# Tensor-engine work split between the segment sum and the node layer in the aggregation pipeline

A Trainium2 kernel in raw Bass, reviewed for correctness before it was run.

## The reference

~~~python
import numpy as np
import jax
import jax.numpy as jnp
def _softmax(x, axis=-1):
    return jax.nn.softmax(x, axis=axis)
def _gelu(x):
    return jax.nn.gelu(x, approximate=True)
def _silu(x):
    return jax.nn.silu(x)
def _sigmoid(x):
    return jax.nn.sigmoid(x)
def _layernorm(x, axis=-1, eps=1e-05):
    m = jnp.mean(x, axis=axis, keepdims=True)
    v = jnp.var(x, axis=axis, keepdims=True)
    return (x - m) / jnp.sqrt(v + eps)
def _scatter_add(tgt, idx, src, axis=0):
    return tgt.at[idx].add(src)
def _segment_sum(src, seg, n):
    return jax.ops.segment_sum(src, seg, n)
kernel_name = 'mk_gnn_preln_d1_gnn_r8_450712'
def setup_inputs(seed: int=0):
    np.random.seed(seed)
    _w = jnp.asarray
    def _rec_inputs():
        import jax
        import jax.numpy as jnp
        _gk = jax.random.key(seed)
        x = -0.000202 + 1 * jax.random.normal(jax.random.fold_in(_gk, 1), (12500, 128), jnp.float32)
        src = jax.random.randint(jax.random.fold_in(_gk, 2), (200000,), 0, 12500, jnp.int32)
        dst = jnp.minimum((12500 * jax.random.uniform(jax.random.fold_in(_gk, 3), (200000,)) ** 2.0).astype(jnp.int32), 99999)
        _o = jnp.argsort(dst, stable=True)
        src = src[_o]
        dst = dst[_o]
        edge_attr_4 = -0.0005303 + 1.00001 * jax.random.normal(jax.random.fold_in(_gk, 12), (200000, 4), jnp.float32)
        edge_weight = jax.random.uniform(jax.random.fold_in(_gk, 13), (200000,), jnp.float32, 0.0, 5.99999)
        node_vec1 = jax.random.uniform(jax.random.fold_in(_gk, 14), (12500, 1), jnp.float32, 0.0, 1)
        return (x, src, dst, edge_attr_4, edge_weight, node_vec1)
    x, src, dst, edge_attr_4, edge_weight, node_vec1 = _rec_inputs()
    def _L0_gnn_setup():
        import jax, jax.numpy as jnp
        import numpy as np
        N_NODES = 6250
        N_EDGES = 62500
        MUL = 32
        NUM_RBF = 8
        CUTOFF = 6.0
        def _forward(node_input, node_attr, edge_sh_attr, edge_scalar_distances, edge_src, edge_dst, sc_ws, sc_wv, lin1_ws, lin1_wv, fc_w1, fc_w2, fc_w3, lin2_ws, lin2_wv, alpha_w):
            N = node_input.shape[0]
            dt = node_input.dtype
            d = edge_scalar_distances[:, None]
            freqs = jnp.arange(1, NUM_RBF + 1, dtype=dt) * (jnp.pi / CUTOFF)
            fd = d * freqs
            small = jnp.abs(fd) < 1e-06
            safe_fd = jnp.where(small, jnp.ones_like(fd), fd)
            rbf = jnp.where(small, jnp.ones_like(fd), jnp.sin(safe_fd) / safe_fd)
            cut = (d <= CUTOFF).astype(dt) * (0.5 * (jnp.cos(jnp.pi * d / CUTOFF) + 1.0))
            rbf = cut * rbf
            h = jax.nn.silu(rbf @ fc_w1 / jnp.sqrt(jnp.asarray(NUM_RBF, dt)))
            h = jax.nn.silu(h @ fc_w2 / jnp.sqrt(jnp.asarray(64.0, dt)))
            weight = h @ fc_w3 / jnp.sqrt(jnp.asarray(64.0, dt))
            w00, w01, w10, w11 = jnp.split(weight, 4, axis=1)
            x_s = node_input[:, :MUL]
            x_v = node_input[:, MUL:].reshape(N, MUL, 3)
            a = node_attr
            def fctp(xs, xv, ws, wv, n_in):
                inv = 1.0 / jnp.sqrt(jnp.asarray(n_in, dt))
                s = xs @ ws * a * inv
                v = jnp.einsum('nim,io->nom', xv, wv) * a[:, :, None] * inv
                return (s, v)
            sc_s, sc_v = fctp(x_s, x_v, sc_ws, sc_wv, MUL)
            l1_s, l1_v = fctp(x_s, x_v, lin1_ws, lin1_wv, MUL)
            gs = l1_s[edge_src]
            gv = l1_v[edge_src]
            sh0 = edge_sh_attr[:, 0:1]
            sh1 = edge_sh_attr[:, 1:4]
            o00 = w00 * gs * sh0
            o01 = w01[:, :, None] * gs[:, :, None] * sh1[:, None, :]
            o10 = w10[:, :, None] * gv * sh0[:, :, None]
            o11 = w11 * (jnp.einsum('ecm,em->ec', gv, sh1) / jnp.sqrt(jnp.asarray(3.0, dt)))
            msg_s = jnp.concatenate([o00, o11], axis=1)
            msg_v = jnp.concatenate([o01, o10], axis=1)
            cnt = jax.ops.segment_sum(jnp.ones((edge_dst.shape[0],), dt), edge_dst, num_segments=N)
            cnt = jnp.clip(cnt, 1.0)[:, None]
            agg_s = jax.ops.segment_sum(msg_s, edge_dst, num_segments=N) / cnt
            agg_v = jax.ops.segment_sum(msg_v, edge_dst, num_segments=N) / cnt[:, :, None]
            inv2 = 1.0 / jnp.sqrt(jnp.asarray(2 * MUL, dt))
            l2_s = agg_s @ lin2_ws * a * inv2
            l2_v = jnp.einsum('nim,io->nom', agg_v, lin2_wv) * a[:, :, None] * inv2
            alpha = jnp.tanh(agg_s @ alpha_w * a * inv2)
            out_s = sc_s + alpha * l2_s
            out_v = sc_v + alpha[:, :, None] * l2_v
            return jnp.concatenate([out_s, out_v.reshape(N, 3 * MUL)], axis=1)
        key = jax.random.key(seed)
        ks = jax.random.split(key, 16)
        f = jnp.float32
        return {'node_input': jax.random.normal(ks[0], (N_NODES, 4 * MUL), dtype=f), 'node_attr': jnp.ones((N_NODES, 1), dtype=f), 'edge_sh_attr': jax.random.normal(ks[1], (N_EDGES, 4), dtype=f), 'edge_scalar_distances': jax.random.uniform(ks[2], (N_EDGES,), dtype=f, minval=0.1, maxval=CUTOFF), 'edge_src': jax.random.randint(ks[3], (N_EDGES,), 0, N_NODES, dtype=jnp.int32), 'edge_dst': jax.random.randint(ks[4], (N_EDGES,), 0, N_NODES, dtype=jnp.int32), 'sc_ws': jax.random.normal(ks[5], (MUL, MUL), dtype=f), 'sc_wv': jax.random.normal(ks[6], (MUL, MUL), dtype=f), 'lin1_ws': jax.random.normal(ks[7], (MUL, MUL), dtype=f), 'lin1_wv': jax.random.normal(ks[8], (MUL, MUL), dtype=f), 'fc_w1': jax.random.normal(ks[9], (NUM_RBF, 64), dtype=f), 'fc_w2': jax.random.normal(ks[10], (64, 64), dtype=f), 'fc_w3': jax.random.normal(ks[11], (64, 4 * MUL), dtype=f), 'lin2_ws': jax.random.normal(ks[12], (2 * MUL, MUL), dtype=f), 'lin2_wv': jax.random.normal(ks[13], (2 * MUL, MUL), dtype=f), 'alpha_w': jax.random.normal(ks[14], (2 * MUL, 1), dtype=f) * 0.1}
    _L0_gnn_all = _L0_gnn_setup()
    _L0_gnn_in = {k: v for k, v in _L0_gnn_all.items() if k in ('sc_ws', 'sc_wv', 'lin1_ws', 'lin1_wv', 'fc_w1', 'fc_w2', 'fc_w3', 'lin2_ws', 'lin2_wv', 'alpha_w')}
    del _L0_gnn_all
    return {'x': x, 'src': src, 'dst': dst, 'edge_attr_4': edge_attr_4, 'edge_weight': edge_weight, 'node_vec1': node_vec1, 'L0_gnn_sc_ws': _L0_gnn_in['sc_ws'], 'L0_gnn_sc_wv': _L0_gnn_in['sc_wv'], 'L0_gnn_lin1_ws': _L0_gnn_in['lin1_ws'], 'L0_gnn_lin1_wv': _L0_gnn_in['lin1_wv'], 'L0_gnn_fc_w1': _L0_gnn_in['fc_w1'], 'L0_gnn_fc_w2': _L0_gnn_in['fc_w2'], 'L0_gnn_fc_w3': _L0_gnn_in['fc_w3'], 'L0_gnn_lin2_ws': _L0_gnn_in['lin2_ws'], 'L0_gnn_lin2_wv': _L0_gnn_in['lin2_wv'], 'L0_gnn_alpha_w': _L0_gnn_in['alpha_w']}
def reference(x, src, dst, edge_attr_4, edge_weight, node_vec1, L0_gnn_sc_ws, L0_gnn_sc_wv, L0_gnn_lin1_ws, L0_gnn_lin1_wv, L0_gnn_fc_w1, L0_gnn_fc_w2, L0_gnn_fc_w3, L0_gnn_lin2_ws, L0_gnn_lin2_wv, L0_gnn_alpha_w):
    import jax
    import jax.numpy as jnp
    def _L0_gnn_ref(node_input, node_attr, edge_sh_attr, edge_scalar_distances, edge_src, edge_dst, sc_ws, sc_wv, lin1_ws, lin1_wv, fc_w1, fc_w2, fc_w3, lin2_ws, lin2_wv, alpha_w):
        import jax, jax.numpy as jnp
        import numpy as np
        N_NODES = 6250
        N_EDGES = 62500
        MUL = 32
        NUM_RBF = 8
        CUTOFF = 6.0
        def _forward(node_input, node_attr, edge_sh_attr, edge_scalar_distances, edge_src, edge_dst, sc_ws, sc_wv, lin1_ws, lin1_wv, fc_w1, fc_w2, fc_w3, lin2_ws, lin2_wv, alpha_w):
            N = node_input.shape[0]
            dt = node_input.dtype
            d = edge_scalar_distances[:, None]
            freqs = jnp.arange(1, NUM_RBF + 1, dtype=dt) * (jnp.pi / CUTOFF)
            fd = d * freqs
            small = jnp.abs(fd) < 1e-06
            safe_fd = jnp.where(small, jnp.ones_like(fd), fd)
            rbf = jnp.where(small, jnp.ones_like(fd), jnp.sin(safe_fd) / safe_fd)
            cut = (d <= CUTOFF).astype(dt) * (0.5 * (jnp.cos(jnp.pi * d / CUTOFF) + 1.0))
            rbf = cut * rbf
            h = jax.nn.silu(rbf @ fc_w1 / jnp.sqrt(jnp.asarray(NUM_RBF, dt)))
            h = jax.nn.silu(h @ fc_w2 / jnp.sqrt(jnp.asarray(64.0, dt)))
            weight = h @ fc_w3 / jnp.sqrt(jnp.asarray(64.0, dt))
            w00, w01, w10, w11 = jnp.split(weight, 4, axis=1)
            x_s = node_input[:, :MUL]
            x_v = node_input[:, MUL:].reshape(N, MUL, 3)
            a = node_attr
            def fctp(xs, xv, ws, wv, n_in):
                inv = 1.0 / jnp.sqrt(jnp.asarray(n_in, dt))
                s = xs @ ws * a * inv
                v = jnp.einsum('nim,io->nom', xv, wv) * a[:, :, None] * inv
                return (s, v)
            sc_s, sc_v = fctp(x_s, x_v, sc_ws, sc_wv, MUL)
            l1_s, l1_v = fctp(x_s, x_v, lin1_ws, lin1_wv, MUL)
            gs = l1_s[edge_src]
            gv = l1_v[edge_src]
            sh0 = edge_sh_attr[:, 0:1]
            sh1 = edge_sh_attr[:, 1:4]
            o00 = w00 * gs * sh0
            o01 = w01[:, :, None] * gs[:, :, None] * sh1[:, None, :]
            o10 = w10[:, :, None] * gv * sh0[:, :, None]
            o11 = w11 * (jnp.einsum('ecm,em->ec', gv, sh1) / jnp.sqrt(jnp.asarray(3.0, dt)))
            msg_s = jnp.concatenate([o00, o11], axis=1)
            msg_v = jnp.concatenate([o01, o10], axis=1)
            cnt = jax.ops.segment_sum(jnp.ones((edge_dst.shape[0],), dt), edge_dst, num_segments=N)
            cnt = jnp.clip(cnt, 1.0)[:, None]
            agg_s = jax.ops.segment_sum(msg_s, edge_dst, num_segments=N) / cnt
            agg_v = jax.ops.segment_sum(msg_v, edge_dst, num_segments=N) / cnt[:, :, None]
            inv2 = 1.0 / jnp.sqrt(jnp.asarray(2 * MUL, dt))
            l2_s = agg_s @ lin2_ws * a * inv2
            l2_v = jnp.einsum('nim,io->nom', agg_v, lin2_wv) * a[:, :, None] * inv2
            alpha = jnp.tanh(agg_s @ alpha_w * a * inv2)
            out_s = sc_s + alpha * l2_s
            out_v = sc_v + alpha[:, :, None] * l2_v
            return jnp.concatenate([out_s, out_v.reshape(N, 3 * MUL)], axis=1)
        return _forward(node_input, node_attr, edge_sh_attr, edge_scalar_distances, edge_src, edge_dst, sc_ws, sc_wv, lin1_ws, lin1_wv, fc_w1, fc_w2, fc_w3, lin2_ws, lin2_wv, alpha_w)
    h = jnp.maximum(_layernorm(x, axis=-1), 0.0)
    x = x + _L0_gnn_ref(h, node_vec1, edge_attr_4, edge_weight, src, dst, L0_gnn_sc_ws, L0_gnn_sc_wv, L0_gnn_lin1_ws, L0_gnn_lin1_wv, L0_gnn_fc_w1, L0_gnn_fc_w2, L0_gnn_fc_w3, L0_gnn_lin2_ws, L0_gnn_lin2_wv, L0_gnn_alpha_w)
    return x
_drawn_inputs = setup_inputs
def setup_inputs(seed=0):
    import zlib
    import numpy as np
    out = dict(_drawn_inputs(seed))
    spreads = {}
    factors = {}
    for name, (base, spread) in spreads.items():
        noise = np.random.default_rng([zlib.crc32(name.encode()), seed]).standard_normal(out[name].shape)
        drawn = base * np.exp(spread * noise) if base else spread * noise
        out[name] = jnp.asarray(drawn.astype(out[name].dtype))
    for name, factor in factors.items():
        out[name] = (out[name] * factor).astype(out[name].dtype)
    return out
~~~

## The kernel before

This version passed the check below.

Parts that the change does not touch are left out, as marked.

~~~python
from contextlib import ExitStack
from dataclasses import dataclass
import numpy as np
import concourse.bass as bass
from concourse import mybir
F32 = mybir.dt.float32
I32 = mybir.dt.int32
ALU = mybir.AluOpType
ACT = mybir.ActivationFunctionType
AX_X = mybir.AxisListType.X
P = 128
NODES, DIM = 12500, 128
EDGES = 200000
MUL, RBF, HID = 32, 8, 64
CUTOFF = 6.0
EPS = 1e-5
TILES = 6
GROUP = TILES * P
SLOTS = 4
QUAD = SLOTS * GROUP
ITERS = EDGES // QUAD
assert EDGES - ITERS * QUAD <= GROUP
SEGS = 16
SEG = QUAD // SEGS
UNIT = 2 * SEG
UNITS = QUAD // (2 * UNIT)
EDGES_PAD = (ITERS + 2) * QUAD
GROUPS = (ITERS + 1) * SLOTS
OFFSET = [u * GROUP for u in range(SLOTS)]
PAIRS = TILES // 2
META = 5 * TILES
HALVES = 2
NEAR = P // HALVES
HALF_GROUP = GROUP // HALVES
assert HALF_GROUP == UNIT == PAIRS * P
NO_NODE = 1 << 20
RING = 3
BURSTS = (52, 52, 24)
BATCH = 26
assert sum(BURSTS) == P
NBLK = -(-NODES // P)
NB = 4
STEPS = NBLK // NB
REST = NBLK - STEPS * NB
REST_ROWS = [min(P, NODES - (STEPS * NB + j) * P) for j in range(REST)]
MSG = 8 * MUL
assert REST == 2 and NB == 4
assert STEPS % RING == 0 and (ITERS - 2 - STEPS) % RING == 0
ROUNDS = ((0, 17, 222), (17, 22, 249))
EARLY = ROUNDS[-1][1]
LATE0 = ROUNDS[0][2]
LOOPED = ITERS - 11
TAIL = NBLK - EARLY * NB
assert LOOPED * SLOTS < LATE0 and (LOOPED - STEPS) % RING == 0
ALPHA, COUNT, COLS = 0, DIM + 1, DIM + 2
LAST_ROWS = 112
assert PAIRS * LAST_ROWS >= EDGES - ITERS * QUAD and EDGES - ITERS * QUAD <= HALF_GROUP
WINDOW_STEPS = (9, 14, 19)
WIDEST_STEP = 20
SPAN = 4 * CUTOFF
TINY = 2e-5 / SPAN
FAR = 65536.0 / SPAN
ROUND = 1.5 * 2 ** 23
TURN = float(np.nextafter(np.float32(2 * np.pi), np.float32(0)))
# ... lines 65 to 86 left out
def gnn_kernel(nc, x, src, dst, sh, dist, node_vec, sc_ws, sc_wv, lin1_ws, lin1_wv,
               fc_w1, fc_w2, fc_w3, lin2_ws, lin2_wv, alpha_w, out):
    lin_table = nc.dram_tensor("lin_table", [NODES, DIM], F32, kind="Internal").ap()
    near_table = nc.dram_tensor("near_table", [GROUPS * P], F32, kind="Internal").ap()
    key_table = nc.dram_tensor("key_table", [GROUPS * GROUP], F32, kind="Internal").ap()
# ... lines 92 to 98 left out
    GB = len(group_blocks())
# ... lines 100 to 119 left out
    with ExitStack() as top:
        def sb(name, shape, dt=F32, ctx=top):
            return ctx.enter_context(nc.sbuf_tensor(name, shape, dt))
        agg = sb("agg", [P, (NBLK + 1) * COLS])
        skip = sb("skip", [P, NBLK * DIM])
        ident = sb("ident", [P, P])
# ... lines 126 to 150 left out
        OB = 3
        lin_out = sb("lin_out", [P, OB, NB, DIM])
        lin_stored = [top.enter_context(nc.semaphore(f"lin_stored{b}")) for b in range(OB)]
        with ExitStack() as st:
            def s1(name, shape, dt=F32):
                return sb(name, shape, dt, st)
            def sem(name):
                return st.enter_context(nc.semaphore(name))
            XB, HB = 6, 3
# ... lines 160 to 196 left out
            psT = st.enter_context(nc.psum_tensor("psT", [P, 2, NB * P], F32))
            psN = st.enter_context(nc.psum_tensor("psN", [P, 2, NB, DIM], F32))
            psW = st.enter_context(nc.psum_tensor("psW", [P, 512], F32))
            psA = st.enter_context(nc.psum_tensor("psA", [P, 512], F32))
# ... lines 201 to 218 left out
            AGG = (NBLK + 1) * COLS
            PIECES = STEPS - 3
            WEIGHT_STEPS = STEPS - 5
# ... lines 222 to 527 left out
        with ExitStack() as st:
# ... lines 529 to 531 left out
            def sem(name):
                sems.append(st.enter_context(nc.semaphore(name)))
# ... lines 534 to 546 left out
            near_key = s2("near_key", [P, GB, NEAR * HALVES])
            near_sums = s2("near_sums", [P, 2, MSG + 1])
            far_hot = s2("far_hot", [P, SLOTS, P])
            near_node = far_hot[:, 0:GB, :]
            assert NEAR * HALVES == P and GB <= SLOTS
            x_in = s2("x_in", [P, NB, DIM])
            rows_in = s2("rows_in", [P, NB, DIM])
            hT_in = s2("hT_in", [P, NB * P])
            sumT = s2("sumT", [P, 2, MSG])
            frac = s2("frac", [P, 2, SEG])
            rbf = s2("rbf", [P, SEG])
# ... lines 558 to 563 left out
            w_s = s2("w_s", [P, TILES, MUL])
            msg = s2("msg", [P, 2, TILES, MSG + 1])
            early = s2("early", [P, 5, EARLY * NB])
            early_gain = s2("early_gain", [P, EARLY * NB])
            assert LATE0 >= (STEPS + 1) * SLOTS
            early_new = (x_in[:], rows_in[:])
            ps_skip = st.enter_context(nc.psum_tensor("ps_skip", [P, NB * P], F32))
            ps_grown = ps_skip[:].rearrange("p (b c) -> p b c", c=DIM)
            ps_h1 = st.enter_context(nc.psum_tensor("ps_h1", [P, 512], F32))
            ps_h2 = st.enter_context(nc.psum_tensor("ps_h2", [P, 512], F32))
            ps_w = st.enter_context(nc.psum_tensor("ps_w", [P, 8 * P], F32))
            ps_near = st.enter_context(nc.psum_tensor("ps_near", [P, 512], F32))
            ps_sums = st.enter_context(nc.psum_tensor("ps_sums", [P, 512], F32))
            ps_meta = st.enter_context(nc.psum_tensor("ps_meta", [P, 512], F32))
# ... lines 578 to 583 left out
            def ps_sumT(i):
                return sums_bank(i)[:, 0:MSG]
            def ps_l2(i):
                return sums_bank(i)[:, MSG:MSG + COLS]
            key_step = sem("key_step")
            early_step, early_alpha, early_gain_set = sem("early_step"), sem("early_alpha"), sem("early_gain_set")
# ... lines 590 to 649 left out
            REST_X = 16 * REST
# ... lines 651 to 654 left out
            KEY_STEPS = HALVES
            NEAR_FIRST, NEAR_PER = GB + 3, 2
            NEAR_STEPS = [NEAR_FIRST + NEAR_PER * (b + 1) for b in range(GB)]
            sums_of = agg[:, 0:EARLY * NB * COLS].rearrange("p (b c) -> p b c", c=COLS)
            skip_of = skip[:].rearrange("p (b c) -> p b c", c=DIM)
            def early_step_in(i, u):
# ... lines 661 to 675 left out
            def message(u):
                m = msg[:, u % 2]
                vec = m[:, :, 2 * MUL:MSG].rearrange("p t (m o c) -> p t m o c", m=3, o=2)
                return m[:, :, 0:MUL], m[:, :, MUL:2 * MUL], vec[:, :, :, 0, :], vec[:, :, :, 1, :]
            def spread_m(ap):
                return ap.unsqueeze(2).to_broadcast([P, TILES, 3, MUL])
            assert [s.num for s in sems] == list(range(sems[0].num, sems[0].num + len(sems)))
            with nc.Fori(0, passes):
                nc.sync.sem_clear(range(sems[0].num, sems[0].num + len(sems)))
                nc.all_engine_barrier()
                with nc.Block() as block:
# ... lines 687 to 706 left out
                        def load_row_ix(s):
                            last_tile = src[bass.ds(s.i * QUAD + (QUAD - HALF_GROUP), HALF_GROUP)].rearrange("(p j) -> j p", j=PAIRS)[PAIRS - 1:PAIRS, :]
                            sp.dma_start(row_ix[:], last_tile, allow_slow_non_contiguous=True).then_inc(row_ix_in, 16)
                        def fetch_rows(k, batch):
                            first = sum(BURSTS[:k])
                            lo, hi = first + batch * BATCH, first + min((batch + 1) * BATCH, BURSTS[k])
                            if lo < hi:
                                _, nodes = nc.values_load_multi_w_load_instructions(
                                    row_ix[0:1, lo:hi], engines=[mybir.EngineType.SP], min_val=0, max_val=NODES - 1,
                                    skip_runtime_bounds_check_because="edges name nodes of the table")
                                for p, node in zip(range(lo, hi), nodes):
                                    sp.dma_start(lin_g[p:p + 1, SLOTS * TILES, :], lin_table[bass.ds(node, 1), :]).then_inc(row_landed[k], 16)
                        load_dist(turn_of(0))
                        load_rest()
                        load_harm(turn_of(0))
                        load_src(turn_of(1))
                        def store_keys(b):
                            n = group_blocks()[b][1]
                            sp.wait_ge(near_step, NEAR_STEPS[b])
                            sp.dma_start(near_table[b * P * P:(b * P + n) * P].rearrange("(g e) -> g e", e=P), near_key[0:n, b, :]).then_inc(near_out, 16)
                            sp.wait_ge(key_step, KEY_STEPS * (b + 1))
                            sp.dma_start(key_table[b * P * GROUP:(b * P + n) * GROUP].rearrange("(g e) -> g e", e=GROUP),
                                         key_all[0:n, b % 2, :]).then_inc(key_out[b], 16)
                        store_keys(0)
                        sp.wait_ge(near_out, 16)
                        sp.wait_ge(key_out[0], 16)
                        load_key(turn_of(0))
                        load_near(turn_of(0))
                        load_dist(turn_of(1))
                        load_row_ix(turn_of(RING))
                        for b in range(1, GB):
                            store_keys(b)
                        sp.wait_ge(near_out, 16 * GB)
                        for b in range(1, GB):
                            sp.wait_ge(key_out[b], 16)
                        load_key(turn_of(1))
                        load_near(turn_of(1))
                        load_harm(turn_of(1))
                        load_dist(turn_of(2))
                        def body(s, share):
                            at_least(sp, msg_ready, s.i * SLOTS)
                            load_src(s.ahead(2))
                            if share and not isinstance(s.i, int):
                                sp.wait_ge(skip_ready, s.i)
                                load_step(s.i - 1)
                            if not isinstance(s.i, int):
                                if s.phase == 1:
                                    sp.wait_ge(row_ix_in, 16 * (s.full + 1))
                                    sp.nop(nofuse=True)
                                fetch_rows((s.phase - 1) % RING, 0)
                            sp.wait_ge(quot_ready, s.i + 1)
                            load_dist(s.ahead(3))
                            load_harm(s.ahead(2))
                            load_key(s.ahead(2))
                            load_near(s.ahead(2))
                            if not isinstance(s.i, int):
                                fetch_rows((s.phase - 1) % RING, 1)
                                if s.phase == 0:
                                    load_row_ix(s.ahead(RING))
                        body(turn_of(0), share=True)
                        with sp.Fori(0, STEPS // RING) as t:
                            for k in range(RING):
                                body(turn_in(t, 1, k), share=True)
                        with sp.Fori(0, (ITERS - 2 - STEPS) // RING) as t:
                            for k in range(RING):
                                body(turn_in(t, 1 + STEPS, k), share=False)
                        sp.wait_ge(gathered[0], landed(turn_of(ITERS), 0))
                        sp.wait_ge(gathered[SLOTS - 1], landed(turn_of(ITERS - 1), SLOTS - 1))
                        sp.wait_ge(src_in[0], src_loads(turn_of(RING * (ITERS // RING))))
                        load_src(turn_of(0))
                        sp.wait_ge(row_ix_in, 16 * ((ITERS - 2) // RING + 1))
                        for c in range(RING):
                            last = turn_of(ITERS - (ITERS - c) % RING)
                            sp.wait_ge(src_in[c], src_loads(last) + (0 if c else 16))
                            sp.wait_ge(key_in[c], loads(last))
                            sp.wait_ge(harm_in[c], loads(last))
                            sp.wait_ge(near_in[c], loads(last))
                            sp.wait_ge(dist_landed[c], loads(turn_of(ITERS + 1 - (ITERS + 1 - c) % RING)))
                        sp.wait_ge(x_landed, REST_X + 16 * STEPS)
                    @block.gpsimd
                    def _(pool):
                        def gather(s, u, first=False):
                            if not first:
                                if u == 0:
                                    pool.wait_ge(src_in[s.phase], src_loads(s))
                                pool.wait_ge(w_s_ready, s.i * SLOTS + u - SLOTS + 1)
                                pool.nop(nofuse=True)
                            rows = slice(0, LAST_ROWS if isinstance(s.i, int) and s.i == ITERS else P)
                            tiles = range(TILES)[held(s.i)]
                            if u == SLOTS - 1 and s.by_rows():
                                tiles = tiles[:-1]
                            for t in tiles:
                                col = t % HALVES * PAIRS + t // HALVES
                                pool.indirect_dma_start(
                                    slot_tiles(s, u)[rows, t, :], None, lin_table,
                                    bass.IndirectOffsetOnAxis(ap=src_ix[rows, s.phase, u, col:col + 1], axis=0)).then_inc(gathered[u], 16)
                        for b in range(OB):
                            pool.wait_ge(lin_stored[b], 16 * (len(range(b, STEPS, OB)) + (REST if b == STEPS % OB else 0)))
                        for u in range(SLOTS):
                            gather(turn_of(0), u, first=True)
                        with pool.Fori(0, (ITERS - 2) // RING) as t:
                            for k in range(RING):
                                for u in range(SLOTS):
                                    gather(turn_in(t, 1, k), u)
                        for u in range(SLOTS):
                            gather(turn_of(ITERS - 1), u)
                        gather(turn_of(ITERS), 0)
                        for u in range(SLOTS):
                            pool.wait_ge(gathered[u], landed(turn_of(ITERS if u == 0 else ITERS - 1), u))
                        pool.dma_reset()
                    @block.tensor
                    def _(pe):
                        def layer1(i, k):
                            i, k = i + k // UNITS, k % UNITS
                            if k == 0:
                                pe.wait_ge(rbf_ready, i + 1)
                            at_least(pe, h1_ready, i * UNITS + k)
                            pe.nop(nofuse=True)
                            rows = slice(k * 4 * RBF, (k + 1) * 4 * RBF)
                            for part in range(2):
                                mm = pe.matmul(ps_h1[:, part * SEG:(part + 1) * SEG], w1[rows, 2 * k + part, :], rbf[rows, :],
                                               start=True, stop=True)
                            mm.then_inc(h1_done, 1)
                        def layer2(i, k):
                            i, k = i + k // UNITS, k % UNITS
                            pe.wait_ge(h1_ready, i * UNITS + k + 1)
                            at_least(pe, h2_ready, i * UNITS + k)
                            pe.nop(nofuse=True)
                            for lo in (0, HID):
                                mm = pe.matmul(ps_h2[lo:lo + HID, 0:UNIT], w2[lo:lo + HID, lo:lo + HID], h1[lo:lo + HID, k % 2, :], start=True, stop=True)
                            mm.then_inc(h2_done, 1)
                        def layer3(i, u):
                            i, u = i + u // SLOTS, u % SLOTS
                            pe.wait_ge(h2_ready, i * UNITS + u + 1)
                            at_least(pe, w_read, i * SLOTS + u)
                            cols = h2[:, u, :].rearrange("p (c j) -> p j c", j=PAIRS)
                            for j in range(PAIRS):
                                mm = pe.matmul(ps_w[:, 2 * j * P:(2 * j + 2) * P], cols[:, j, :], w3[:], start=True, stop=True)
                            mm.then_inc(w_ready, 1)
                        def near_layer(i, u):
                            n = i * SLOTS + u
                            pe.wait_ge(msg_ready, n + 1)
                            at_least(pe, near_copied, n)
                            pe.nop(nofuse=True)
                            for j in range(PAIRS):
                                for half in range(1 if isinstance(i, int) and i == ITERS else HALVES):
                                    t = j * HALVES + half
                                    mm = pe.matmul(ps_near[half * NEAR:(half + 1) * NEAR, 0:MSG + 1], onehot[:, u % 2, t, :], msg[:, u % 2, t, :],
                                                   start=(j == 0), stop=(j == PAIRS - 1))
                            mm.then_inc(near_ready, 1)
                        def segment_sum(i, u):
                            n = i * SLOTS + u
                            pe.wait_ge(near_copied, n + 1)
                            pe.wait_ge(far_ready, n + 1)
                            if not last_group(i):
                                at_least(pe, sumT_ready, n)
                                pe.wait_ge(agg_ready, n + 1)
                            for c in range(2):
                                mm = pe.matmul(ps_sumT(i)[:, c * P:(c + 1) * P], near_sums[:, u % 2, c * P:(c + 1) * P], far_hot[:, u, :], start=True, stop=True)
                            mm.then_inc(sums_ready, 1)
                        def node_layer(i, u):
                            n = i * SLOTS + u
                            pe.wait_ge(sumT_ready, n + 1)
                            if not last_group(i):
                                pe.wait_ge(agg_ready, n + 1)
                            pe.matmul(ps_l2(i)[:, COUNT:COLS], far_hot[:, u, :], near_sums[:, u % 2, MSG:], start=True, stop=True)
                            pe.matmul(ps_l2(i)[:, 0:1 + HID], sumT[:, u % 2, 0:P], w_lin2[:, 0, :], start=True, stop=True)
                            pe.matmul(ps_l2(i)[:, 1 + HID:COUNT], sumT[:, u % 2, P:], w_lin2[:, 1, 0:HID], start=True, stop=True).then_inc(l2_ready, 1)
                        def turn_rows(i):
                            pe.wait_ge(centered, i + 1)
                            at_least(pe, skip_ready, i)
                            for b, rows in skip_rows(i):
                                mm = pe.transpose(ps_skip[:, b * P:b * P + rows], rows_in[0:rows, b, :], ident[0:rows, 0:rows])
                            mm.then_inc(rows_turned, 1)
                        def skip_layer(i):
                            pe.wait_ge(hT_ready, i + 1)
                            for b, rows in skip_rows(i):
                                mm = pe.matmul(ps_skip[0:rows, b * P:(b + 1) * P], hT_in[:, b * P:b * P + rows], w_sc[:], start=True, stop=True)
                            mm.then_inc(sc_done, 1)
                        layer1(0, 0)
                        layer1(0, 1)
                        layer2(0, 0)
                        layer1(0, 2)
                        layer2(0, 1)
                        layer3(0, 0)
                        def body(i, share=False, last=False):
                            for u in range(SLOTS):
                                if share and u == 1:
                                    turn_rows(i)
                                layer3(i, u + 1)
                                near_layer(i, u)
                                if u > 0:
                                    node_layer(i, u - 1)
                                elif not isinstance(i, int) or i > 0:
                                    node_layer(i - 1, SLOTS - 1)
                                if not last or u + 3 <= SLOTS:
                                    layer1(i, u + 3)
                                if not last or u + 2 <= SLOTS:
                                    layer2(i, u + 2)
                                if last and u == SLOTS - 1:
                                    near_layer(ITERS, 0)
                                segment_sum(i, u)
                                if share and u == 1:
                                    skip_layer(i)
                        body(0, share=True)
                        with pe.Fori(1, STEPS + 1) as i:
                            body(i, share=True)
                        with pe.Fori(STEPS + 1, ITERS - 1) as i:
                            body(i)
                        body(ITERS - 1, last=True)
                        segment_sum(ITERS, 0)
                        node_layer(ITERS - 1, SLOTS - 1)
                        node_layer(ITERS, 0)
                    @block.scalar
                    def _(act):
                        def distances(s):
                            act.wait_ge(dist_landed[s.phase], loads(s))
                            at_least(act, quot_ready, s.i)
                            act.activation(far[:], dist_in[:, s.phase], ACT.Abs, scale=float(1 / SPAN)).then_inc(far_step, 1)
                        def sines(i):
                            act.wait_ge(frac_ready, i + 1)
                            act.activation(frac[:], frac[:], ACT.Sin, scale=TURN).then_inc(sine_ready, 1)
                            act.wait_ge(sine_ready, i + 1)
                            act.activation(frac[:, 1, :], frac[:, 1, :], ACT.Square).then_inc(square_ready, 1)
                        def silu1(i, k):
                            i, k = i + k // UNITS, k % UNITS
                            act.wait_ge(h1_done, i * UNITS + k + 1)
                            at_least(act, h2_done, i * UNITS + k - 1)
                            act.activation(h1[:, k % 2, :], ps_h1[:, 0:UNIT], ACT.Silu,
                                           scale=float(RBF ** -0.5)).then_inc(h1_ready, 1)
                        def silu2(i, k):
                            i, k = i + k // UNITS, k % UNITS
                            act.wait_ge(h2_done, i * UNITS + k + 1)
                            at_least(act, w_ready, i * SLOTS - SLOTS + k + 1)
                            act.activation(h2[:, k, :], ps_h2[:, 0:UNIT], ACT.Silu,
                                           scale=float(HID ** -0.5)).then_inc(h2_ready, 1)
                        def scale_lin(s, u):
                            s, u = s.ahead(u // SLOTS), u % SLOTS
                            n = s.i * SLOTS + u
                            wait_rows(act, s, u)
                            act.wait_ge(harm_in[s.phase], loads(s))
                            at_least(act, w_s_ready, n - 1)
                            for j in range(TILES)[held(s.i)]:
                                last = act.activation(lin_sh0[:, u % 2, j, :], slot_tiles(s, u)[:, j, :], ACT.Copy,
                                                      scale=harm[:, s.phase, u, harm_col(j):harm_col(j) + 1])
                            last.then_inc(lin_sh0_ready, 1)
                        def copy_near(i, u):
                            n = i * SLOTS + u
                            act.wait_ge(near_ready, n + 1)
                            at_least(act, l2_ready, n - 1)
                            act.activation(near_sums[:, u % 2, :], ps_near[:, 0:MSG + 1], ACT.Copy).then_inc(near_copied, 1)
                        def copy_sums(i, u):
                            act.wait_ge(sums_ready, i * SLOTS + u + 1)
                            act.activation(sumT[:, u % 2, :], ps_sumT(i), ACT.Copy).then_inc(sumT_ready, 1)
                        def center(i):
                            act.wait_ge(x_landed, REST_X + 16 * i)
                            for b, rows in skip_rows(i):
                                last = act.activation(rows_in[0:rows, b, :], x_in[0:rows, b, :], ACT.Relu, bias=minus_mean[0:rows, bass.ds(skip_block(i, b), 1)])
                            last.then_inc(centered, 1)
                        def copy_rows(i):
                            act.wait_ge(rows_turned, i + 1)
                            blk, rows = skip_rows(i)[-1]
                            act.activation(hT_in[:, 0:blk * P + rows], ps_skip[:, 0:blk * P + rows], ACT.Copy).then_inc(hT_ready, 1)
                        def scale_sc(i):
                            act.wait_ge(sc_done, i + 1)
                            for b, rows in skip_rows(i):
                                last = act.activation(ps_skip[0:rows, b * P:(b + 1) * P], ps_skip[0:rows, b * P:(b + 1) * P], ACT.Copy,
                                                      scale=row_scale[0:rows, bass.ds(skip_block(i, b), 1)])
                            last.then_inc(sc_scaled, 1)
                        def early_tanh(r):
                            cols = round_blocks(r)
                            act.wait_ge(early_step, 4 * r + 4)
                            act.activation(early[:, 4, cols], early[:, 3, cols], ACT.Tanh).then_inc(early_alpha, 1)
                        def grow_early(n):
                            act.wait_ge(early_gain_set, round_of(n) + 1)
                            act.wait_ge(agg_ready, slot_of(n) + 1)
                            at_least(act, early_new_ready, n)
                            for j in range(NB):
                                blk = n * NB + j
                                last = act.activation(ps_grown[:, j, :], sums_of[:, blk, 1:COUNT], ACT.Copy,
                                                      scale=early_gain[:, blk:blk + 1])
                            last.then_inc(early_grown_ready, 1)
                        def store_early(n):
                            act.wait_ge(early_new_ready, n + 1)
                            act.dma_start(node_rows(out, n), early_new[n % 2]).then_inc(early_stored[n % 2], 16)
                        distances(turn_of(0))
                        sines(0)
                        silu1(0, 0)
                        silu1(0, 1)
                        silu2(0, 0)
                        silu1(0, 2)
                        silu2(0, 1)
                        distances(turn_of(1))
                        for u in range(2):
                            scale_lin(turn_of(0), u)
                        def body(s, share=False, last=False):
                            i = s.i
                            for u in range(SLOTS):
                                if u == 0:
                                    sines(i + 1)
                                if u == 1 and not last:
                                    distances(s.ahead(2))
                                copy_near(i, u)
                                if share and u == 1:
                                    copy_rows(i)
                                if share and u == 2:
                                    scale_sc(i)
                                if not last or u + 3 <= SLOTS:
                                    silu1(i, u + 3)
                                if not last or u + 2 <= SLOTS:
                                    silu2(i, u + 2)
                                if share and u == 0:
                                    center(i)
                                if last and u == SLOTS - 1:
                                    copy_near(ITERS, 0)
                                copy_sums(i, u)
                                if not last or u + 2 <= SLOTS:
                                    scale_lin(s, u + 2)
                                if scales_in(i, u) is not None:
                                    early_tanh(scales_in(i, u))
                                if early_step_in(i, u) is not None:
                                    grow_early(early_step_in(i, u))
                                if early_step_in(i, u - 1) is not None:
                                    store_early(early_step_in(i, u - 1))
                        body(turn_of(0), share=True)
                        with act.Fori(0, STEPS // RING) as t:
# ... lines 1033 to 1044 left out
                    def _(dve):
# ... lines 1046 to 1087 left out
                        def quotient(s):
# ... lines 1089 to 1094 left out
                            dve.scalar_tensor_tensor(out=ps_quot, in0=dist_in[:, s.phase], scalar=CUTOFF, in1=ps_quot,
                                                     op0=ALU.is_le, op1=ALU.mult).then_inc(quot_ready, 1)
                        dve.memset(msg[:, :, :, MSG:], 1.0).then_inc(agg_ready, 1)
                        advance()
                        keys(0)
# ... lines 1100 to 1136 left out
                        def columns(s, u):
# ... lines 1138 to 1140 left out
                            h = held(i)
                            far = dve.tensor_scalar(far_hot[:, u, :], iota1[:], near_at_node[:, s.phase, u:u + 1], None, ALU.is_equal)
                            if isinstance(i, int) and i == ITERS:
                                far.then_inc(far_set, 1)
                                dve.wait_ge(far_set, 1)
                                far = dve.memset(far_hot[NEAR:, u, :], 0.0)
                            far.then_inc(far_ready, 1)
                            at_least(dve, near_ready, n - 1)
# ... lines 1149 to 1173 left out
                        def early_scales(r):
                            cols = round_blocks(r)
                            dve.tensor_scalar(early[:, 0, cols], sums_of[:, cols, COUNT], 1.0, None, ALU.max).then_inc(early_step, 1)
                            dve.wait_ge(early_step, 4 * r + 1)
                            dve.reciprocal(early[:, 1, cols], early[:, 0, cols]).then_inc(early_step, 1)
# ... lines 1179 to 1203 left out
                        def accumulate(i, u):
# ... lines 1205 to 1213 left out
                            for k, (part, added) in enumerate(((at_lo, lo_added), (at_hi, agg_ready))):
                                rows = agg[:, bass.ds(blk * COLS + k * COLS, COLS)]
                                dve.scalar_tensor_tensor(out=rows, in0=ps_l2(i), scalar=part[:, bass.ds(g, 1)],
                                                         in1=rows, op0=ALU.mult, op1=ALU.add).then_inc(added, 1)
                        fractions(0)
# ... lines 1219 to 1271 left out
        with ExitStack() as st:
            def s3(name, shape, dt=F32):
                return sb(name, shape, dt, st)
            def sem(name):
                return st.enter_context(nc.semaphore(name))
            OWN = NB - 1
# ... lines 1278 to 1288 left out
            TAIL0 = EARLY * NB
            whole = agg[:, TAIL0 * COLS:NBLK * COLS].rearrange("p (b c) -> p b c", c=COLS)
            result = skip[:, TAIL0 * DIM:].rearrange("p (b c) -> p b c", c=DIM)
            LAST = STEPS - EARLY
# ... lines 1293 to 1300 left out
            with nc.Block() as block:
# ... lines 1302 to 1312 left out
                def _(dve):
                    def own_block(blk, rows):
                        for part in range(2):
                            done = dve.scalar_tensor_tensor(out=in_parts(result[rows, blk, :])[part], in0=by_parts(whole[rows, blk, 1:COUNT])[part],
                                                            scalar=gain[rows, blk:blk + 1], in1=in_parts(result[rows, blk, :])[part],
                                                            op0=ALU.mult, op1=ALU.add)
                        return done
                    dve.tensor_scalar(count[:], whole[:, :, COUNT], 1.0, None, ALU.max).then_inc(at_least_one, 1)
                    dve.wait_ge(at_least_one, 1)
                    dve.reciprocal(inv[:], count[:]).then_inc(inv_ready, 1)
# ... lines 1323 to 1335 left out
                def _(act):
# ... lines 1337 to 1339 left out
                    for blks in (range(0, OWN), range(NB, NB + OWN), range(LAST * NB, LAST * NB + 1)):
                        for blk in blks:
                            last = act.activation(grown[:, blk, :], whole[:, blk, 1:COUNT], ACT.Copy, scale=gain[:, blk:blk + 1])
                        last.then_inc(grown_ready, 1)
                    act.wait_ge(added_by_pool, 2)
# ... lines 1345 to 1351 left out
def kernel(x, src, dst, edge_attr_4, edge_weight, node_vec1, L0_gnn_sc_ws, L0_gnn_sc_wv, L0_gnn_lin1_ws, L0_gnn_lin1_wv,
# ... lines 1353 to 1367 left out
    for name, a in inputs.items():
        arrays[f"in_{name}"] = np.ascontiguousarray(a)
        args.append(nc.dram_tensor(f"in_{name}", arrays[f"in_{name}"].shape, mybir.dt.from_np(arrays[f"in_{name}"].dtype),
                                   kind="ExternalInput").ap())
    args.append(nc.dram_tensor("out_dram", (NODES, DIM), F32, kind="ExternalOutput").ap())
# ... lines 1373 to 1375 left out
~~~

## The change

Each group of edges is reduced to per-node sums by matmuls against `far_hot`, copied out of PSUM by the scalar engine, and multiplied by the `lin2` weights. The per-node edge count needs only `near_sums` and `far_hot`, not the copied `sumT`. The change therefore issues the count matmul with the segment sum, where its operands are already present. This takes one small matmul out of `node_layer`, which waits for the scalar engine's copy, and shortens the path to `l2_ready`.

~~~diff
--- before.py
+++ after.py
@@ -863,14 +863,14 @@
                                 pe.wait_ge(agg_ready, n + 1)
                             for c in range(2):
                                 mm = pe.matmul(ps_sumT(i)[:, c * P:(c + 1) * P], near_sums[:, u % 2, c * P:(c + 1) * P], far_hot[:, u, :], start=True, stop=True)
                             mm.then_inc(sums_ready, 1)
+                            pe.matmul(ps_l2(i)[:, COUNT:COLS], far_hot[:, u, :], near_sums[:, u % 2, MSG:], start=True, stop=True)
                         def node_layer(i, u):
                             n = i * SLOTS + u
                             pe.wait_ge(sumT_ready, n + 1)
                             if not last_group(i):
                                 pe.wait_ge(agg_ready, n + 1)
-                            pe.matmul(ps_l2(i)[:, COUNT:COLS], far_hot[:, u, :], near_sums[:, u % 2, MSG:], start=True, stop=True)
                             pe.matmul(ps_l2(i)[:, 0:1 + HID], sumT[:, u % 2, 0:P], w_lin2[:, 0, :], start=True, stop=True)
                             pe.matmul(ps_l2(i)[:, 1 + HID:COUNT], sumT[:, u % 2, P:], w_lin2[:, 1, 0:HID], start=True, stop=True).then_inc(l2_ready, 1)
                         def turn_rows(i):
                             pe.wait_ge(centered, i + 1)
~~~

## The check

The check is the build for the chip, then a run in the instruction-level simulator with its race detector on. The run must end, and the outputs must be finite and agree with the reference within bounds. The ways it can end:

A. it passes
B. a data race: two accesses to the same memory (SBUF, PSUM or DRAM) that nothing orders, a PSUM bank conflict among them
C. a semaphore race: a wait that different increments can meet, or an increment or clear that is not ordered with a wait and can change what the wait sees
D. deadlock or hang: instructions wait on each other for ever, whether the build finds the cycle, the simulator stops, or the run times out
E. NaN or inf turns up in an output or on the way
F. wrong values: finite, but they differ from the reference by more than the check allows
G. a read of memory that was never written or still holds another tile's data, or an access out of bounds
H. the build refuses the kernel: no space, an operand or instruction that the hardware rules do not allow, or a check of the builder such as low-precision accumulation
I. the chip stops the program with an error

## The review, before the run

**PSUM bank of the sums (highest risk).** `ps_sumT(i)` is `sums_bank(i)[:, 0:MSG]`, columns 0..255. `ps_l2(i)` is `sums_bank(i)[:, MSG:MSG + COLS]`, columns 256..385. `ps_sums` is `[P, 512]` F32, exactly 2 KiB per partition, so both views share one bank. `COUNT` is 129, so the moved matmul writes column 385 on all 128 partitions, which covers all four quadrants.

The order for group n in the new code is:
- PE: two matmuls into `ps_sumT`, with `mm.then_inc(sums_ready, 1)` on the second.
- PE: the count matmul into column 385, with no wait before it and no increment on it.
- ACT: `act.wait_ge(sums_ready, i * SLOTS + u + 1)`, then the Copy that reads `ps_sumT(i)`.

The increment fires when the second sum matmul completes, so it says nothing about the count matmul behind it. ACT can begin reading 256 columns while PE is still writing column 385. In the other direction, the count matmul does not wait for `sumT_ready`. Its completion is signalled only by later PE increments, such as `l2_ready`. Nothing orders the PE write and the ACT read.

The bytes are disjoint, but the bank and quadrants are the same. The Trainium skill's page "PSUM — Partial Sum Buffer" says that a TensorE write and a ScalarE read there collide even at disjoint columns, that the hardware does not arbitrate, and that the guard must be per bank and quadrant.

Before the change the matmul stood behind `pe.wait_ge(sumT_ready, n + 1)`, which comes from ACT's finished copy. That wait kept the bank private.

The code elsewhere follows the bank rule. `segment_sum` waits `agg_ready, n + 1` before it writes columns 0..255, although DVE reads only columns 256..385. For the writes to columns 0..255, that wait matters only because the bank is shared.

The pattern recurs for every group from n = 0. The final group is no exception: whichever bank `sums_bank(ITERS)` selects, its `ps_sumT` and `ps_l2` come from that same call.

**DVE against the count column.** `accumulate` reads `ps_l2`. For ordinary groups, `segment_sum` has already waited `agg_ready >= n + 1`. The memset supplies one increment and each earlier group one, so the previous read is finished. Safe.

**Count result to DVE.** `l2_ready` is on a later matmul of the same engine, and matmuls complete in program order. Safe.

**Operands.** `near_sums[:, u % 2, MSG:]` and `far_hot[:, u, :]` are covered by `near_copied, n + 1` and `far_ready, n + 1` in `segment_sum`. Reads now happen earlier, so buffer reuse is no tighter. `copy_near` still waits on `l2_ready`, which follows the count matmul.

**Semaphore counts.** No increment or wait was added or removed. `sums_ready` still rises once per group, as does `l2_ready`. No new cycle appears, because the moved matmul waits for nothing.

**Written bits.** Each matmul uses `start=True, stop=True`. Clearing the bits leaves the data alone, and no group accumulates across instructions in this bank. The later `ps_l2` matmuls do not erase column 385.

**Shapes and numerics.** The matmul is unchanged: 128 by 128 against one column. With serial execution the values are identical.

**Least trust.** The count matmul after `mm.then_inc(sums_ready, 1)`, against `copy_sums`. The remaining doubt is whether the detector reports this pair. A check on bytes alone would miss it, and a check on timing might if the one-column matmul always finished before ACT started. A check on ordering by bank sees it at the first group.

A 0.09, B 0.86, C 0.01, D 0.01, E 0.005, F 0.01, G 0.005, H 0.005, I 0.005

Forecast: B.

## The result

The version failed with a data race.

~~~text
PsumBankConflict: PSUM bank conflict (core 0): Activation READ(ps_sums) and the earlier PE WRITE(ps_sums) both use PSUM bank 6, partitions 0-31, and nothing orders them: the earlier instruction is PE instruction #232 and engine Activation is only synchronized with PE instructions through #231. Two engines may not access one 2048-byte PSUM bank within the same 32-partition quadrant at the same time, reads included and whether or not their bytes overlap (here partitions 0-127 on PE and 0-127 on Activation): the bank is one single-ported RAM per partition and the hardware does not arbitrate. On trn2 the NEFF runs to completion and NRT reports TRAINIUM_NC_ERROR_TYPE_PSUM_COLLISION (NRT_EXEC_COMPLETED_WITH_ERR, code 1004), a colliding read can return corrupted data and a colliding Activation or DVE write is mostly dropped; measured for every pairing of a PE write, an Activation read or write and a DVE read or write in one block, clean across quadrants and across banks. Order the two with a semaphore wait, or put them on different banks. (neuron-cc's scheduler fences such pairs, in a pass concourse does not run; Tile serializes the accesses to each PSUM bank.)
Prior Instruction I-3964 :  PE Matmult out=[dt.float32@ps_sums_set+385:[[512, 128], [1, 1]]] in=[dt.float32@near_sums_set+256:[[514, 128], [1, 1]], dt.float32@far_hot_set:[[512, 128], [1, 128]]] start_tensor_calc=True stop_tensor_calc=True tile_size=(128, 128) tile_position=(0, 0) 
Current Instruction I-4620 : ACT Activation wait:S[sums_ready]>=1 out=[dt.float32@sumT_set:[[512, 128], [1, 256]]] in=[dt.float32@ps_sums_set:[[512, 128], [1, 256]], 0, 1, 0] func=ActivationFunctionType.Copy  update:S[sumT_ready]++1
~~~

## The repair

A later version passed the same check. Against the failing version:

~~~diff
--- before.py
+++ after.py
@@ -855,22 +855,22 @@
                                                    start=(j == 0), stop=(j == PAIRS - 1))
                             mm.then_inc(near_ready, 1)
                         def segment_sum(i, u):
                             n = i * SLOTS + u
                             pe.wait_ge(near_copied, n + 1)
                             pe.wait_ge(far_ready, n + 1)
                             if not last_group(i):
                                 at_least(pe, sumT_ready, n)
                                 pe.wait_ge(agg_ready, n + 1)
+                            pe.matmul(ps_l2(i)[:, COUNT:COLS], far_hot[:, u, :], near_sums[:, u % 2, MSG:], start=True, stop=True)
                             for c in range(2):
                                 mm = pe.matmul(ps_sumT(i)[:, c * P:(c + 1) * P], near_sums[:, u % 2, c * P:(c + 1) * P], far_hot[:, u, :], start=True, stop=True)
                             mm.then_inc(sums_ready, 1)
-                            pe.matmul(ps_l2(i)[:, COUNT:COLS], far_hot[:, u, :], near_sums[:, u % 2, MSG:], start=True, stop=True)
                         def node_layer(i, u):
                             n = i * SLOTS + u
                             pe.wait_ge(sumT_ready, n + 1)
                             if not last_group(i):
                                 pe.wait_ge(agg_ready, n + 1)
                             pe.matmul(ps_l2(i)[:, 0:1 + HID], sumT[:, u % 2, 0:P], w_lin2[:, 0, :], start=True, stop=True)
                             pe.matmul(ps_l2(i)[:, 1 + HID:COUNT], sumT[:, u % 2, P:], w_lin2[:, 1, 0:HID], start=True, stop=True).then_inc(l2_ready, 1)
                         def turn_rows(i):
                             pe.wait_ge(centered, i + 1)
~~~

## Which parts matter

Each of these was run through the same check:

- only the part of the repair at lines 864 to 864 (from `for c in range(2):`) of the failing version: failed with a data race, as before
- only the part of the repair at lines 867 to 867 (from `pe.matmul(ps_l2(i)[:, COUNT:COLS], far_hot[:, u, :], near_sums[:, u % `) of the failing version: read memory that it had not written, or went out of bounds ("RuntimeError: Attempt to read data for psum tensor ps_sums (id: 10) accessed memory that's partially uninitialized")

## Why

**The fault.** The change put the count matmul behind the signal that releases the scalar engine:

`mm.then_inc(sums_ready, 1)`
`pe.matmul(ps_l2(i)[:, COUNT:COLS], far_hot[:, u, :], near_sums[:, u % 2, MSG:], start=True, stop=True)`

`mm` is the second of the two matmuls into `ps_sumT(i)`, so `sums_ready` rises when that matmul completes. The count matmul is the next PE instruction and carries no increment. `copy_sums` waits only with `act.wait_ge(sums_ready, i * SLOTS + u + 1)` and then reads `ps_sumT(i)`. Before that read, nothing tells ACT that the count matmul has finished. Nor does PE wait for this copy before issuing it, since `pe.wait_ge(sumT_ready, n + 1)` stands later, in `node_layer`.

**Why disjoint columns do not help.** `ps_sumT(i)` is columns 0 to 255 of `sums_bank(i)`, and `ps_l2(i)` starts at `MSG` = 256. The count column is 256 + 129 = 385, which is the offset in the message: `ps_sums_set+385`. `ps_sums` has 512 fp32 columns, 2048 bytes, which is one bank. Both accesses span 128 partitions, so they share every quadrant.

**How the message comes about.** The ACT instruction waits for `S[sums_ready]>=1`. With `i * SLOTS + u + 1` = 1 that is i = 0, u = 0, the first group. The tool names PE instruction #232 as the writer and says that ACT is synchronized with PE only through #231. This fits the code: the increment sits on the matmul directly before the count matmul.

**What the repair does.** It moves the count matmul above the `for c in range(2):` loop. The matmul now runs after `segment_sum`'s own waits and before the matmul that raises `sums_ready`. The Trainium skill's page "PSUM — Partial Sum Buffer" states that matmuls start and complete in program order. The increment therefore covers the count write too. This cures the race, because the write is really ordered before ACT's read. The sum matmuls that follow with `start=True` clear written bits in the bank, not the data in column 385. The repaired version passed.

**Which lines matter.** Both halves of the move are needed.
- With only the added line, the count matmul is issued twice, the trailing copy is still behind the signal, and the race remains.
- With only the removal, no count matmul is left. The run then stops on a read of partially uninitialized `ps_sums`. By the code, column 385 has lost its only visible writer, while `accumulate` reads all of `ps_l2(i)` as `in0`. The excerpt shown does not name the reading instruction.

**What is not settled.** The message printed reports one conflict, at the first group, and says nothing of later groups; the same lines run for each of them. `sums_bank` and `last_group` are left out, so the bank of the last group is not visible. Attaching the `sums_ready` increment to the trailing count matmul would also order it before the copy (not run). Whether either placement saves time is not shown.

## On a chip

Yes, it can do harm: the Trainium skill's page "PSUM — Partial Sum Buffer" reports that a TensorE write overlapping a ScalarE read in one bank and quadrant raises `PSUM_COLLISION`, even at disjoint columns, and that the colliding read mostly returns wrong data, which here would enter `sumT`. The run would finish with status 1004, though near the edge of the overlap a read can come back wrong without the error being raised. Whether this one-column matmul and the copy overlap in time on a given trip is shown by nothing here.

## The review in hindsight

The forecast was right, in letter and in cause. The deciding step was to ask which instruction carries the `sums_ready` increment and which PE instruction comes after it: "The increment fires when the second sum matmul completes, so it says nothing about the count matmul behind it." The second step was to compare the two accesses by bank and quadrant: column 385 against columns 0 to 255 of one 512-column tensor. The review also named the guard that the move had lost, `pe.wait_ge(sumT_ready, n + 1)`.

It placed the first conflict at n = 0, and the tool's `wait:S[sums_ready]>=1` agrees. The places it called safe, such as the written bits and the count result to DVE, are consistent with the repaired version's pass. No real flaw shows in the review.

## What to carry to other kernels

When an instruction is moved past one that carries a semaphore increment, list what that semaphore releases and check whether the moved instruction touches the same PSUM bank. Judge PSUM by bank and 32-partition quadrant, not by columns: a one-column write can conflict with a read of other columns. If a reader is released by a matmul's completion, check that every other matmul into that bank and quadrant either stands before the signalling one, since matmuls complete in program order, or waits for the reader to finish, as the other `node_layer` matmuls do here. Check a moved matmul also against the bank's earlier readers and any accumulation group open there. A wait that seems to serve only one operand may also be keeping a bank private.
